# A change to a kernel

A Trainium2 kernel in Tile for eight cores. Each change is traced through the code before it is run; then its result is given, and at the end why.

## The inputs

From the reference program:

~~~python
kernel_name = 'mk_adaln_ffn_d1_seqx_r8_f92179'
_drawn_inputs = setup_float32
def setup_float32(seed: int=0):
    np.random.seed(seed)
    _w = jnp.asarray
    def _rec_inputs():
        import jax
        import jax.numpy as jnp
        _rk = jax.random.key(0)
        x = 7.22e-05 + 1 * jax.random.normal(jax.random.fold_in(_rk, 1), (16, 128, 256), jnp.float32)
        _lenS = 128 - jax.random.randint(jax.random.fold_in(_rk, 7), (16,), 0, max(1, 128 // 4) + 1, jnp.int32)
        _lenS2 = 128 - jax.random.randint(jax.random.fold_in(_rk, 8), (16,), 0, max(1, 128 // 4) + 1, jnp.int32)
        cond_2048 = jax.random.bernoulli(jax.random.fold_in(_rk, 11), 0.5063, (16, 256)).astype(jnp.float32)
        return (x, cond_2048)
    x, cond_2048 = _rec_inputs()
    def _L0_cond_setup():
        import jax, jax.numpy as jnp
        import numpy as np
        NH = 8
        NEG = -1e+30
        key = jax.random.key(0)
        k1, k2, k3, k4 = jax.random.split(key, 4)
        B, D, T = (4, 128, 256)
        x = jax.random.normal(k1, (B, D, T), dtype=jnp.float32)
        mask = jax.random.randint(k2, (B, T), 0, 2).astype(jnp.float32)
        lim = float(np.sqrt(6.0 / (D + D)))
        Wq = jax.random.uniform(k3, (D, D), dtype=jnp.float32, minval=-lim, maxval=lim)
        Wo = jax.random.uniform(k4, (D, D), dtype=jnp.float32, minval=-lim, maxval=lim)
        return {'x': x, 'mask': mask, 'Wq': Wq, 'Wo': Wo}
    _L0_cond_all = _L0_cond_setup()
    _L0_cond_in = {k: v for k, v in _L0_cond_all.items() if k in ('Wq', 'Wo')}
    del _L0_cond_all
    def _L0_ffn_setup():
        import jax, jax.numpy as jnp
        import numpy as np
        B, S, H, I, E = (2, 256, 256, 176, 8)
        TOP_K = 2
        key = jax.random.key(0)
        k0, k1, k2, k3, k4 = jax.random.split(key, 5)
        scale = float(np.sqrt(2.0 / (H + I)))
        return {'hidden_states': jax.random.normal(k0, (B, S, H), dtype=jnp.float32), 'router_w': jax.random.normal(k1, (E, H), dtype=jnp.float32) * H ** (-0.5), 'gate_w': jax.random.normal(k2, (E, I, H), dtype=jnp.float32) * scale, 'up_w': jax.random.normal(k3, (E, I, H), dtype=jnp.float32) * scale, 'down_w': jax.random.normal(k4, (E, H, I), dtype=jnp.float32) * scale}
    _L0_ffn_all = _L0_ffn_setup()
    _L0_ffn_in = {k: v for k, v in _L0_ffn_all.items() if k in ('router_w', 'gate_w', 'up_w', 'down_w')}
    del _L0_ffn_all
    return {'x': x, 'cond_2048': cond_2048, 'L0_cond_Wq': _L0_cond_in['Wq'], 'L0_cond_Wo': _L0_cond_in['Wo'], 'L0_ffn_router_w': _L0_ffn_in['router_w'], 'L0_ffn_gate_w': _L0_ffn_in['gate_w'], 'L0_ffn_up_w': _L0_ffn_in['up_w'], 'L0_ffn_down_w': _L0_ffn_in['down_w']}
def setup_float32(seed=0):
    import zlib
    import numpy as np
    out = dict(_drawn_inputs(seed))
    spreads = {}
    factors = {}
    for name, (base, spread) in spreads.items():
        noise = np.random.default_rng([zlib.crc32(name.encode()), seed]).standard_normal(out[name].shape)
        drawn = base * np.exp(spread * noise) if base else spread * noise
        out[name] = jnp.asarray(drawn.astype(out[name].dtype))
    for name, factor in factors.items():
        out[name] = (out[name] * factor).astype(out[name].dtype)
    return out
def setup_inputs():
    return {k: jnp.asarray(v).astype(jnp.bfloat16) for k, v in setup_float32(0).items()}
~~~

## The kernel

This version passes the check below.

~~~python
import concourse.bass as bass
from concourse import mybir
from concourse.masks import make_identity
from concourse.replica_groups import get_cc_xor_peer_info
F32, BF16, U32 = mybir.dt.float32, mybir.dt.bfloat16, mybir.dt.uint32
ACTF = mybir.ActivationFunctionType
ALU = mybir.AluOpType
ET = mybir.EngineType
E, I, H, NH, DK = 8, 176, 256, 8, 16
SAFE = 4 * 75.0
NJ = E * I // 128
def input_shard_spec():
    c = ("core_a", "core_b", "hbm")
    return {"x": (c, None, None), "cond_2048": (c, None)}
def kernel(tc, ins, outs):
    nc = tc.nc
    x, mask = ins["x"], ins["cond_2048"]
    out = outs[0]
    with tc.tile_pool(name="sb", bufs=1) as sb, \
         tc.tile_pool(name="wk", bufs=4) as wk, \
         tc.tile_pool(name="pt", bufs=4) as ptp, \
         tc.tile_pool(name="ps", bufs=1, space=bass.MemoryType.PSUM) as ps, \
         nc.allow_low_precision("bf16 operands"), \
         tc.manual_schedule(engines={ET.PE, ET.Activation, ET.DVE, ET.SP, ET.Pool}):
        xs = sb.tile([128, 2, 256], BF16, name="xs")
        mbc = sb.tile([128, 2, 256], BF16, name="mbc")
        wq = sb.tile([128, 128], BF16, name="wq")
        wo = sb.tile([128, 128], BF16, name="wo")
        rw = sb.tile([E, 256], BF16, name="rw")
        gT = sb.tile([128, 2, E * I], BF16, name="gT")
        uT = sb.tile([128, 2, E * I], BF16, name="uT")
        wdr = sb.tile([128, E, 2, I], BF16, name="wdr")
        wd = sb.tile([128, 2, NJ, E, 16], BF16, name="wd")
        dT = sb.tile([128, NJ, 256], BF16, name="dT")
        ident = sb.tile([128, 128], BF16, name="ident")
        nc.sync.dma_start(out=wq[:], in_=ins["L0_cond_Wq"][:, :])
        nc.scalar.dma_start(out=xs[:, 0, :], in_=x[0, :, :])
        nc.sync.dma_start(out=mbc[:], in_=mask[:, :].partition_broadcast(128))
        nc.sync.dma_start(out=xs[:, 1, :], in_=x[1, :, :])
        nc.sync.dma_start(out=wo[:], in_=ins["L0_cond_Wo"][:, :])
        make_identity(nc, ident[:])
        nc.gpsimd.dma_start(out=rw[:], in_=ins["L0_ffn_router_w"][:, :])
        nc.gpsimd.dma_start(out=wdr[:], in_=ins["L0_ffn_down_w"][:, :, :].rearrange("e (p a) i -> p e a i", a=2))
        iota = sb.tile([128, E, 16], F32, name="iota")
        nc.gpsimd.iota(iota[:], [[1, E], [0, 16]], base=0, channel_multiplier=0, allow_small_or_imprecise_dtypes=True)
        for W, n in ((gT, "gate"), (uT, "up")):
            nc.sync.dma_start_transpose(out=W[:], in_=ins[f"L0_ffn_{n}_w"][:, :, :].rearrange("e i h -> (e i) h"))
        zz = sb.tile([128, 128], BF16, name="zz")
        wqp = sb.tile([128, NH, 32], BF16, name="wqp")
        c128 = sb.tile([128, NH], BF16, name="c128")
        onesb = sb.tile([128, NH], BF16, name="onesb")
        nc.vector.memset(zz[:], 0.0)
        nc.vector.memset(wqp[:], 0.0)
        nc.vector.memset(c128[:], 1.0 / 128)
        nc.vector.memset(onesb[:], 1.0)
        oh = [sb.tile([128, E, 16], BF16, name=f"oh{b}") for b in range(2)]
        for a in range(2):
            nc.gpsimd.tensor_copy(wd[:, a].rearrange("p j e i -> p e j i"), wdr[:, :, a, :].rearrange("p e (i j) -> p e j i", i=16))
        for a in range(2):
            nc.sync.dma_start_transpose(out=dT[:, :, a * 128:(a + 1) * 128], in_=wd[:, a].rearrange("p j e i -> p (j e i)"))
        def bank(k, dt=F32, banks=1):
            n = banks * (512 if dt == F32 else 1024)
            return ps.tile([128, n], dt, name=f"bk{k}_{n}", offset=2048 * k)
        warm = bank(5)
        def warmup(n):
            for _ in range(n):
                nc.tensor.matmul(warm[:, 0:128], lhsT=zz[:], rhs=zz[:], start=True, stop=True, skip_group_check=True)
        T = lambda name, shp, dt=BF16: [sb.tile(shp, dt, name=f"{name}{b}") for b in range(2)]
        xm, nm, nxm, XT, rm = (T(n, s) for n, s in (("xm", [128, 256]), ("nm", [128, 256]), ("nxm", [128, 256]), ("XT", [128, 2, 128]), ("rm", [128, 128])))
        VM, ndl, cx, cT, y = (T(n, s) for n, s in (("VM", [128, 2, NH, 17]), ("ndl", [128, NH]), ("cx", [128, 2, NH, 16]), ("cT", [128, 256]), ("y", [128, 256])))
        wfac = T("wfac", [128, 1], F32)
        qT = [T(f"qT{b}", [128, 256]) for b in range(2)]
        woT = sb.tile([128, 128], BF16, name="woT")
        rT = sb.tile([128, 2, E], BF16, name="rT")
        hgw = lambda g: wqp[:, g * 4:(g + 1) * 4, :].rearrange("p h d -> p (h d)")
        pqs, pvs, pcs, Ps = {}, {}, {}, {}
        def qmm(b, g):
            pqs[b, g] = bank({(0, 0): 7, (0, 1): 4, (1, 0): 7, (1, 1): 6}[b, g])
            nc.tensor.matmul(pqs[b, g][:, 0:256], lhsT=hgw(g), rhs=xs[:, b, :], start=True, stop=True)
        def qcp(b, g):
            nc.vector.tensor_tensor(out=qT[b][g][:], in0=pqs[b, g][:, 0:256], in1=mbc[:, b, :], op=ALU.mult)
        def xmul(b):
            nc.vector.tensor_tensor(out=xm[b][:], in0=xs[:, b, :], in1=mbc[:, b, :], op=ALU.mult)
        def vmm(b):
            pv = bank(6 + b)[:, 0:272].rearrange("p (k h c) -> p k h c", k=2, c=17)
            for k in range(2):
                ks = slice(k * 128, (k + 1) * 128)
                nc.tensor.matmul(pv[:, k, :, 0:16], lhsT=xm[b][:, ks], rhs=wqp[:, :, 0:16], start=True, stop=True, skip_group_check=True)
                nc.tensor.matmul(pv[:, k, :, 16], lhsT=mbc[:, b, ks], rhs=c128[:], start=True, stop=True, skip_group_check=True)
            pvs[b] = pv
        def vcp(b):
            nc.vector.tensor_copy(VM[b][:], pvs[b])
        def uniform(b):
            junk = wk.tile([128, 256], BF16, name="junk")
            nx = wk.tile([128, 1], F32, name="nx")
            nd = wk.tile([128, 1], F32, name="nd")
            nc.vector.scalar_tensor_tensor(out=junk[:], in0=mbc[:, b, :], scalar=1.0, in1=xs[:, b, :], op0=ALU.subtract, op1=ALU.mult, accum_out=nx[:])
            nc.vector.tensor_scalar(out=nm[b][:], in0=mbc[:, b, :], scalar1=1.0, scalar2=None, op0=ALU.subtract, op1=ALU.add, accum_out=nd[:])
            nc.vector.tensor_scalar(out=nxm[b][:], in0=nm[b][:], scalar1=nx[:, 0:1], scalar2=None, op0=ALU.mult)
            nc.vector.tensor_scalar(out=ndl[b][:], in0=onesb[:], scalar1=nd[:, 0:1], scalar2=1.0 / 128, op0=ALU.mult, op1=ALU.mult)
        def smm(b, h2):
            g, hl = h2 // 2, (h2 % 2) * 2
            pS = bank(2 * (h2 % 2), banks=2)
            for k in range(2):
                for d in range(2):
                    r = 32 * (hl + d)
                    nc.tensor.matmul(pS[:, d * 512 + k * 256:d * 512 + (k + 1) * 256], lhsT=qT[b][g][r:r + 32, k * 128:(k + 1) * 128],
                                     rhs=qT[b][g][r:r + 32, :], start=True, stop=True)
            Ps[b, h2] = pS
        def ex(b, h2, split=False):
            P = ptp.tile([128, 2, 2, 256], BF16, name="P")
            s = Ps[b, h2][:].rearrange("p (d k q) -> p d k q", d=2, k=2)
            if split:
                for k in range(2):
                    nc.scalar.activation(P[:, :, k, :], s[:, :, k, :], ACTF.Exp, scale=0.25)
            else:
                nc.scalar.activation(P[:], s, ACTF.Exp, scale=0.25)
            Ps[b, h2] = P
        def ctx(b, h2):
            if h2 == 0:
                pcs[b] = bank(4)[:].rearrange("p (a f) -> p a f", a=2)[:, :, 0:136].rearrange("p a (h c) -> p a h c", c=17)
            for d in range(2):
                h = h2 * 2 + d
                for qt in range(2):
                    for k in range(2):
                        nc.tensor.matmul(pcs[b][:, qt, h, :], lhsT=Ps[b, h2][:, d, k, qt * 128:(qt + 1) * 128], rhs=VM[b][:, k, h, :],
                                         start=(h == 0 and qt == 0 and k == 0), stop=False, skip_group_check=True)
        bad = sb.tile([128, 2], BF16, name="bad")
        flag = sb.tile([1, 1], mybir.dt.int32, name="flag")
        sqn = sb.tile([128, 2, 2 * NH], F32, name="sqn")
        def norms(b):
            sq = wk.tile([128, 2 * NH, 16], BF16, name="sq")
            v = VM[b][:, :, :, 0:16].rearrange("p k h c -> p (k h) c")
            nc.vector.tensor_tensor(out=sq[:], in0=v, in1=v, op=ALU.mult)
            nc.vector.tensor_reduce(out=sqn[:, b, :], in_=sq[:], axis=mybir.AxisListType.X, op=ALU.add)
        def check():
            ok = wk.tile([128, 4 * NH], F32, name="ok")
            nc.vector.tensor_scalar(out=ok[:], in0=sqn[:].rearrange("p b n -> p (b n)"), scalar1=SAFE, scalar2=None, op0=ALU.is_le, op1=ALU.add, accum_out=bad[:, 0:1])
            pf = bank(7)
            nc.tensor.matmul(pf[0:1, 0:1], lhsT=bad[:, 0:1], rhs=onesb[:, 0:1], start=True, stop=True)
            nc.vector.tensor_copy(flag[:], pf[0:1, 0:1])
        def exact():
            big = wk.tile([128, 256], BF16, name="big")
            vu = wk.tile([128, 2, 128], BF16, name="vu")
            nmx = wk.tile([128, 2], F32, name="nmx")
            den = wk.tile([128, 2], F32, name="den")
            qh = wk.tile([32, 256], BF16, name="qh")
            rdn = wk.tile([128, 2, 1], F32, name="rdn")
            cxs = wk.tile([128, 2, 128], BF16, name="cxs")
            P = wk.tile([128, 2, 256], BF16, name="Pe")
            PT = wk.tile([128, 4, 128], BF16, name="PTe")
            for b in range(2):
                nc.vector.tensor_scalar(out=big[:], in0=mbc[:, b, :], scalar1=1.0, scalar2=4.0e30 / 128, op0=ALU.subtract, op1=ALU.mult)
                pv = bank(7)
                for k in range(2):
                    nc.tensor.matmul(pv[:, k * 128:(k + 1) * 128], lhsT=xs[:, b, k * 128:(k + 1) * 128], rhs=wqp[:, :, 0:16], start=(k == 0), stop=(k == 1), skip_group_check=True)
                nc.vector.tensor_copy(vu[:].rearrange("p k f -> p (k f)"), pv[:, 0:256])
                with tc.For_i(0, NH, 1) as h:
                    pq = bank(6)
                    nc.tensor.matmul(pq[0:32, 0:256], lhsT=wqp[:, bass.ds(h, 1), :].rearrange("p o c -> p (o c)"), rhs=xs[:, b, :], start=True, stop=True)
                    nc.vector.tensor_tensor(out=qh[:], in0=pq[0:32, 0:256], in1=mbc[0:32, b, :], op=ALU.mult)
                    pS = bank(2)
                    for qt in range(2):
                        qs = slice(qt * 128, (qt + 1) * 128)
                        nc.tensor.matmul(pS[:, qt * 256:(qt + 1) * 256], lhsT=mbc[:, b, qs], rhs=big[:], start=(qt == 0), stop=False, skip_group_check=True)
                        nc.tensor.matmul(pS[:, qt * 256:(qt + 1) * 256], lhsT=qh[:, qs], rhs=qh[:], start=False, stop=(qt == 1), skip_group_check=True)
                    s = pS[:].rearrange("p (a k) -> p a k", a=2)
                    nc.vector.tensor_reduce(out=nmx[:], in_=s, axis=mybir.AxisListType.X, op=ALU.max, negate=True)
                    nc.vector.tensor_scalar(out=nmx[:], in0=nmx[:], scalar1=0.25, scalar2=None, op0=ALU.mult)
                    for qt in range(2):
                        nc.scalar.activation(P[:, qt, :], s[:, qt, :], ACTF.Exp, scale=0.25, bias=nmx[:, qt:qt + 1], accum_out=den[:, qt:qt + 1])
                    pT = bank(3, BF16)
                    for n in range(4):
                        nc.tensor.transpose(pT[:, n * 128:(n + 1) * 128], P[:, n // 2, (n % 2) * 128:(n % 2 + 1) * 128], ident[:])
                    nc.vector.tensor_copy(PT[:].rearrange("p n q -> p (n q)"), pT[:, 0:512])
                    pc = bank(7)
                    for n in range(4):
                        nc.tensor.matmul(pc[:, (n // 2) * 16:(n // 2 + 1) * 16], lhsT=PT[:, n, :], rhs=vu[:, n % 2, bass.ds(h * 16, 16)], start=(n % 2 == 0), stop=(n % 2 == 1), skip_group_check=True)
                    nc.vector.reciprocal(rdn[:, :, 0], den[:])
                    nc.vector.tensor_tensor(out=cxs[:, :, bass.ds(h * 16, 16)], in0=pc[:, 0:32].rearrange("p (a c) -> p a c", a=2), in1=rdn[:].to_broadcast([128, 2, 16]), op=ALU.mult)
                if b == 0:
                    for qt in range(2):
                        nc.tensor.matmul(pcs[0][:, qt, :, 0:16], lhsT=ident[:], rhs=cxs[:, qt].rearrange("p (h c) -> p h c", c=16), start=(qt == 0), stop=False, skip_group_check=True)
                        nc.tensor.matmul(pcs[0][:, qt, :, 16], lhsT=ident[:], rhs=onesb[:], start=False, stop=(qt == 1), skip_group_check=True)
                else:
                    pT = bank(3, BF16)
                    for qt in range(2):
                        nc.tensor.transpose(pT[:, qt * 128:(qt + 1) * 128], cxs[:, qt], ident[:])
                    nc.vector.tensor_copy(nxm[1][:], pT[:, 0:256])
                    nc.vector.tensor_copy(wq1[:].rearrange("p h c -> p (h c)"), ident[:])
                    nc.vector.memset(nm[1][:], 1.0)
                    nc.vector.memset(ndl[1][:], 1.0 / 128)
                    nc.vector.memset(VM[1][:], 0.0)
                    nc.vector.memset(Ps[1, 0][:], 0.0)
                    for g in range(2):
                        nc.vector.memset(qT[1][g][:], 0.0)
        wq1 = sb.tile([128, NH, 16], BF16, name="wq1")
        def init(b):
            for qt in range(2):
                qs = slice(qt * 128, (qt + 1) * 128)
                nc.tensor.matmul(pcs[b][:, qt, :, 0:16], lhsT=nxm[b][:, qs], rhs=wq1[:] if b else wqp[:, :, 0:16], start=False, stop=False, skip_group_check=True)
                nc.tensor.matmul(pcs[b][:, qt, :, 16], lhsT=nm[b][:, qs], rhs=ndl[b][:], start=False, stop=False, skip_group_check=True)
        rcs = {}
        def recip(b):
            rcs[b] = wk.tile([128, 2, NH, 1], F32, name="rc")
            nc.vector.reciprocal(rcs[b][:], pcs[b][:, :, :, 16:17])
        def norm(b):
            nc.vector.tensor_tensor(out=cx[b][:], in0=pcs[b][:, :, :, 0:16], in1=rcs[b][:].to_broadcast([128, 2, NH, 16]), op=ALU.mult)
        pr, v8s, pms, pTs = {}, {}, {}, {}
        M = T("M", [128, E])
        def rproj(b):
            pm = bank(3 if b else 6)[:, 0:8]
            for qt in range(2):
                nc.tensor.matmul(pm, lhsT=cx[b][:, qt].rearrange("p h c -> p (h c)"), rhs=rT[:, qt, :], start=(qt == 0), stop=(qt == 1))
            pms[b] = pm
        def rmcopy(b):
            nc.vector.tensor_copy(M[b][:], pms[b])
        def ctrans(b):
            pT = bank(4 if b else 7, BF16)
            for qt in range(2):
                nc.tensor.transpose(pT[:, qt * 128:(qt + 1) * 128], cx[b][:, qt].rearrange("p h c -> p (h c)"), ident[:])
            pTs[b] = pT
        def ctcopy(b):
            nc.vector.tensor_copy(cT[b][:], pTs[b][:, 0:256])
        def rlog(b):
            pr[b] = bank(3 if b else 5)[:, 0:8]
            nc.tensor.matmul(pr[b], lhsT=woT[:], rhs=M[b][:], start=True, stop=True)
            v8s[b] = wk.tile([128, 8], F32, name="v8")
        def rmax(b):
            nc.vector.max(out=v8s[b][:], in_=pr[b])
        def rarg(b):
            i8 = wk.tile([128, 8], U32, name="i8")
            nc.vector.max_index(out=i8[:], in_max=v8s[b][:], in_values=pr[b])
            i8s[b] = i8
        def onehot(b):
            nc.vector.scalar_tensor_tensor(out=oh[b][:].rearrange("p e o -> p (e o)"), in0=iota[:].rearrange("p e o -> p (e o)"), scalar=i8s[b][:, 0:1], in1=wfac[b][:, 0:1].to_broadcast([128, 128]), op0=ALU.is_equal, op1=ALU.mult)
        def oproj(b):
            pXs[b] = bank(4 if b else 6)[:, 0:256]
            for tt in range(2):
                nc.tensor.matmul(pXs[b][:, tt * 128:(tt + 1) * 128], lhsT=cT[b][:, tt * 128:(tt + 1) * 128], rhs=woT[:], start=True, stop=True, skip_group_check=True)
        def ocopy(b):
            o = XT[b][:].rearrange("p a e -> p (a e)")
            if b:
                nc.scalar.copy(o, pXs[b])
            else:
                nc.vector.tensor_copy(o, pXs[b])
        def rmask(b):
            pOs[b] = bank(3 if b else 5, BF16)
            nc.tensor.transpose(pOs[b][:, 0:128], oh[b][:].rearrange("p e o -> p (e o)"), ident[:])
        def mcopy(b):
            nc.vector.tensor_copy(rm[b][:], pOs[b][:, 0:128])
        pXs, pOs, dzs, i8s = {}, {}, {}, {}
        def gap(b):
            dzs[b] = wk.tile([128, 1], F32, name="dz")
            nc.vector.tensor_tensor(out=dzs[b][:], in0=v8s[b][:, 0:1], in1=v8s[b][:, 1:2], op=ALU.subtract)
        ths = {}
        def tweight(b):
            ths[b] = wk.tile([128, 1], F32, name="th")
            nc.scalar.activation(ths[b][:], dzs[b][:], ACTF.Tanh, scale=0.5)
        def weight(b):
            nc.vector.tensor_scalar(out=wfac[b][:], in0=ths[b][:], scalar1=1.0, scalar2=0.5, op0=ALU.add, op1=ALU.mult)
        CH = [list(range(j, min(j + 2, NJ))) for j in range(0, NJ, 2)]
        gus, acts, pys = {}, {}, {}
        def gu(b, c):
            kg, ku = (((7, 7), (6, 6), (0, 0), (1, 1), (2, 2), (7, 7)), ((6, 6), (0, 0), (1, 1), (2, 2), (3, 0), (7, 1)))[b][c]
            if kg == ku:
                t = bank(kg)
                gus[b, c] = [t[:, s * 256:(s + 1) * 256].rearrange("p (n t) -> p n t", t=128) for s in range(2)]
            else:
                gus[b, c] = [bank(k)[:, 0:256].rearrange("p (n t) -> p n t", t=128) for k in (kg, ku)]
            for d, j in enumerate(CH[c]):
                for tt in range(2):
                    for s, W in ((0, gT), (1, uT)):
                        nc.tensor.matmul(gus[b, c][s][:, d, :], lhsT=W[:, tt].rearrange("p (n j) -> p j n", j=NJ)[:, j, :], rhs=XT[b][:, tt, :],
                                         start=(d == 0 and tt == 0 and (s == 0 or kg != ku)), stop=(s == 1 and tt == 1), skip_group_check=True)
        ts, ums = {}, {}
        def silu(b, c):
            n = len(CH[c])
            ts[b, c] = wk.tile([128, 2, 128], BF16, name="t")
            nc.scalar.activation(ts[b, c][:, 0:n], gus[b, c][0][:, 0:n], ACTF.Silu)
        def tanh(b, c):
            n = len(CH[c])
            ts[b, c] = wk.tile([128, 2, 128], BF16, name="t")
            nc.scalar.activation(ts[b, c][:, 0:n], gus[b, c][0][:, 0:n], ACTF.Tanh, scale=0.5)
        def half(b, c):
            n = len(CH[c])
            s = wk.tile([128, 2, 128], BF16, name="s")
            nc.vector.scalar_tensor_tensor(out=s[:, 0:n], in0=ts[b, c][:, 0:n], scalar=1.0, in1=gus[b, c][0][:, 0:n], op0=ALU.add, op1=ALU.mult)
            ts[b, c] = s
        def um(b, c, f=1.0):
            n = len(CH[c])
            ums[b, c] = wk.tile([128, 2, 128], BF16, name="um")
            m = rm[b][:].rearrange("p (o t) -> p o t", o=1).to_broadcast([128, n, 128])
            if f == 1.0:
                nc.vector.tensor_tensor(out=ums[b, c][:, 0:n], in0=gus[b, c][1][:, 0:n], in1=m, op=ALU.mult)
            else:
                nc.vector.scalar_tensor_tensor(out=ums[b, c][:, 0:n], in0=gus[b, c][1][:, 0:n], scalar=f, in1=m, op0=ALU.mult, op1=ALU.mult)
        def mul(b, c, eng=None):
            n = len(CH[c])
            a = acts[b, c] = wk.tile([128, 2, 128], BF16, name="a")
            (eng or nc.vector).tensor_tensor(out=a[:, 0:n], in0=ts[b, c][:, 0:n], in1=ums[b, c][:, 0:n], op=ALU.mult)
        def resid(b):
            xv = xs[:, b, :].rearrange("p (q a) -> p a q", a=2)
            pys[b] = [bank(k) for k in ((4, 6) if b else (5,))]
            for q, t in enumerate(pys[b]):
                for a in range(2):
                    w = 128 // len(pys[b])
                    nc.tensor.matmul(t[:, a * w:(a + 1) * w], lhsT=ident[:], rhs=xv[:, a, q * w:(q + 1) * w], start=(a == 0), stop=False, skip_group_check=True)
        def down(b, c):
            for d, j in enumerate(CH[c]):
                for q, t in enumerate(pys[b]):
                    w = 128 // len(pys[b])
                    nc.tensor.matmul(t[:, 0:2 * w], lhsT=acts[b, c][:, d, :], rhs=dT[:, j, :].rearrange("p (a q) -> p a q", a=2)[:, :, q * w:(q + 1) * w],
                                     start=False, stop=(j == NJ - 1), skip_group_check=True)
        def fin(b):
            for q, t in enumerate(pys[b]):
                w = 128 // len(pys[b])
                yv = y[b][:].rearrange("p (q a) -> p a q", a=2)[:, :, q * w:(q + 1) * w]
                pv = t[:, 0:2 * w].rearrange("p (a q) -> p a q", a=2)
                if b and q == 0:
                    nc.vector.tensor_copy(yv, pv)
                else:
                    nc.scalar.copy(yv, pv)
        warmup(18)
        pw = bank(6, BF16)
        nc.tensor.transpose(pw[:, 0:128], wq[:], ident[:])
        nc.vector.tensor_copy(wqp[:, :, 0:16], pw[:, 0:128].rearrange("p (h d) -> p h d", h=NH))
        nc.gpsimd.tensor_copy(wq1[:], wqp[:, :, 0:16])
        warmup(5)
        qmm(0, 0)
        qmm(0, 1)
        warmup(4)
        qcp(0, 0)
        xmul(0)
        smm(0, 0)
        ex(0, 0, True)
        qcp(0, 1)
        vmm(0)
        smm(0, 1)
        ex(0, 1)
        vcp(0)
        xmul(1)
        qmm(1, 0)
        qcp(1, 0)
        vmm(1)
        vcp(1)
        smm(0, 2)
        ex(0, 2)
        qmm(1, 1)
        norms(0)
        norms(1)
        qcp(1, 1)
        check()
        ctx(0, 0)
        smm(0, 3)
        ex(0, 3)
        uniform(0)
        ctx(0, 1)
        init(0)
        pw = bank(6, BF16)
        nc.tensor.transpose(pw[:, 0:128], wo[:], ident[:])
        for tt in range(2):
            nc.tensor.transpose(pw[:, 128 + tt * 8:136 + tt * 8], rw[:, tt * 128:(tt + 1) * 128], ident[0:E, 0:E])
        nc.vector.tensor_copy(woT[:], pw[:, 0:128])
        nc.vector.tensor_copy(rT[:], pw[:, 128:144].rearrange("p (g e) -> p g e", g=2))
        smm(1, 0)
        ex(1, 0)
        ctx(0, 2)
        warmup(6)
        ctx(0, 3)
        _, (fv,) = nc.values_load_multi_w_load_instructions(flag[0:1, 0:1], engines=[ET.PE, ET.Activation, ET.DVE, ET.Pool, ET.SP], min_val=0, max_val=4096, skip_runtime_bounds_check_because="a count of at most 4096")
        with tc.If(fv < 128 * 4 * NH, preferred_fallthrough_block=False):
            exact()
        recip(0)
        norm(0)
        smm(1, 1)
        ex(1, 1)
        uniform(1)
        warmup(4)
        smm(1, 2)
        ex(1, 2)
        rproj(0)
        ctrans(0)
        rmcopy(0)
        ctcopy(0)
        ctx(1, 0)
        init(1)
        rlog(0)
        rmax(0)
        gap(0)
        tweight(0)
        oproj(0)
        ocopy(0)
        rarg(0)
        weight(0)
        onehot(0)
        smm(1, 3)
        ex(1, 3)
        ctx(1, 1)
        gu(0, 0)
        tanh(0, 0)
        rmask(0)
        mcopy(0)
        gu(0, 1)
        tanh(0, 1)
        ctx(1, 2)
        ctx(1, 3)
        um(0, 0, 0.5)
        recip(1)
        gu(0, 2)
        silu(0, 2)
        norm(1)
        half(0, 0)
        mul(0, 0, nc.gpsimd)
        gu(0, 3)
        um(0, 1, 0.5)
        rproj(1)
        ctrans(1)
        rmcopy(1)
        ctcopy(1)
        half(0, 1)
        mul(0, 1, nc.gpsimd)
        gu(0, 4)
        silu(0, 3)
        rlog(1)
        oproj(1)
        ocopy(1)
        rmax(1)
        um(0, 2)
        mul(0, 2, nc.gpsimd)
        gap(1)
        rarg(1)
        tweight(1)
        weight(1)
        silu(0, 4)
        gu(0, 5)
        silu(0, 5)
        um(0, 3)
        mul(0, 3, nc.gpsimd)
        resid(0)
        down(0, 0)
        onehot(1)
        um(0, 4)
        mul(0, 4, nc.gpsimd)
        gu(1, 0)
        um(0, 5)
        mul(0, 5, nc.gpsimd)
        down(0, 1)
        rmask(1)
        mcopy(1)
        silu(1, 0)
        recv = [sb.tile([128, 8, 256], BF16, name=f"recv{b}") for b in range(2)]
        ov = out[:, :, :].rearrange("(r b) p t -> b p r t", r=8)
        GR = ((1, 6), (6, 8))
        def send(b):
            for arm in tc.SwitchCoreId([ET.Pool, ET.SP], n=128):
                r = arm.logical % 8
                if r:
                    info = get_cc_xor_peer_info(arm.logical, r, node_id_4=arm.node_id_4)
                    slot = cc.sems[2 * b + (r >= GR[1][0])]
                    for hs in (slice(0, 128), slice(128, 256)):
                        cc.remote_dma(recv[b][:, r, hs], y[b][:, hs], remote_sem=slot, pid=info.peer_pid, routing_id=info.peer_routing_id,
                                      dma_engine_mask=info.peer_dma_mask)
                else:
                    cnt = [2 * sum(bin(get_cc_xor_peer_info(arm.logical + q, q, node_id_4=arm.node_id_4).peer_dma_mask).count("1") for q in range(*g)) for g in GR]
                    if b == 0:
                        cc.wait_entry_barrier(synchronizes=[recv[0][:], recv[1][:]])
                    nc.sync.dma_start(out=ov[b, :, 0], in_=y[b][:])
                    for g in range(2):
                        rs = slice(*GR[g])
                        cc.wait_inc(cc.sems[2 * b + g], cnt[g], acquire=[recv[b][:, rs]])
                        nc.sync.dma_start(out=ov[b, :, rs], in_=recv[b][:, rs])
        with tc.collective(replica_groups=[list(range(8))], shared_outs=[recv[0][:], recv[1][:]], sems=4) as cc:
            um(1, 0)
            mul(1, 0)
            gu(1, 1)
            silu(1, 1)
            um(1, 1)
            down(0, 2)
            gu(1, 2)
            silu(1, 2)
            mul(1, 1)
            um(1, 2)
            mul(1, 2, nc.gpsimd)
            down(0, 3)
            down(0, 4)
            gu(1, 3)
            down(0, 5)
            silu(1, 3)
            fin(0)
            send(0)
            um(1, 3)
            gu(1, 4)
            silu(1, 4)
            um(1, 4)
            mul(1, 3)
            resid(1)
            down(1, 0)
            gu(1, 5)
            silu(1, 5)
            mul(1, 4)
            um(1, 5)
            mul(1, 5)
            down(1, 1)
            down(1, 2)
            down(1, 3)
            down(1, 4)
            down(1, 5)
            fin(1)
            send(1)
~~~

## The check

Each version is built for the chip and then run in the instruction-level simulator with its race detector on. The run must end, and the outputs must be finite and agree with the reference within bounds. A version can fail by a data race, a semaphore race, a deadlock, NaN or inf, wrong values, a read of memory that it has not written, or a refusal by the build. The simulator fills memory that was never written with NaN and refuses most reads of bytes that still belong to an earlier tile. Tile gives a tile its slot at its first write; tiles of one tag take their slots in the order in which the code first writes them, while other ready work may be reordered; a deadlock over slots is found when the kernel is built.

## Change 1, to the kernel above

~~~diff
--- before.py
+++ after.py
@@ -47,6 +47,10 @@
             nc.sync.dma_start_transpose(out=W[:], in_=ins[f"L0_ffn_{n}_w"][:, :, :].rearrange("e i h -> (e i) h"))
         zz = sb.tile([128, 128], BF16, name="zz")
         wqp = sb.tile([128, NH, 32], BF16, name="wqp")
+        hsel = sb.tile([128, 4], BF16, name="hsel")
+        nc.vector.memset(hsel[:], 0.0)
+        for n in range(4):
+            nc.vector.memset(hsel[n * 32:(n + 1) * 32, n:n + 1], 1.0)
         c128 = sb.tile([128, NH], BF16, name="c128")
         onesb = sb.tile([128, NH], BF16, name="onesb")
         nc.vector.memset(zz[:], 0.0)
@@ -62,9 +66,9 @@
             n = banks * (512 if dt == F32 else 1024)
             return ps.tile([128, n], dt, name=f"bk{k}_{n}", offset=2048 * k)
         warm = bank(5)
-        def warmup(n):
+        def warmup(n, t=warm):
             for _ in range(n):
-                nc.tensor.matmul(warm[:, 0:128], lhsT=zz[:], rhs=zz[:], start=True, stop=True, skip_group_check=True)
+                nc.tensor.matmul(t[:, 0:128], lhsT=zz[:], rhs=zz[:], start=True, stop=True, skip_group_check=True)
         T = lambda name, shp, dt=BF16: [sb.tile(shp, dt, name=f"{name}{b}") for b in range(2)]
         xm, nm, nxm, XT, rm = (T(n, s) for n, s in (("xm", [128, 256]), ("nm", [128, 256]), ("nxm", [128, 256]), ("XT", [128, 2, 128]), ("rm", [128, 128])))
         VM, ndl, cx, cT, y = (T(n, s) for n, s in (("VM", [128, 2, NH, 17]), ("ndl", [128, NH]), ("cx", [128, 2, NH, 16]), ("cT", [128, 256]), ("y", [128, 256])))
@@ -98,9 +102,9 @@
             nc.vector.tensor_scalar(out=nm[b][:], in0=mbc[:, b, :], scalar1=1.0, scalar2=None, op0=ALU.subtract, op1=ALU.add, accum_out=nd[:])
             nc.vector.tensor_scalar(out=nxm[b][:], in0=nm[b][:], scalar1=nx[:, 0:1], scalar2=None, op0=ALU.mult)
             nc.vector.tensor_scalar(out=ndl[b][:], in0=onesb[:], scalar1=nd[:, 0:1], scalar2=1.0 / 128, op0=ALU.mult, op1=ALU.mult)
-        def smm(b, h2):
+        def smm(b, h2, pS=None):
             g, hl = h2 // 2, (h2 % 2) * 2
-            pS = bank(2 * (h2 % 2), banks=2)
+            pS = pS or bank(2 * (h2 % 2), banks=2)
             for k in range(2):
                 for d in range(2):
                     r = 32 * (hl + d)
@@ -127,16 +131,23 @@
                                          start=(h == 0 and qt == 0 and k == 0), stop=False, skip_group_check=True)
         bad = sb.tile([128, 2], BF16, name="bad")
         flag = sb.tile([1, 1], mybir.dt.int32, name="flag")
-        sqn = sb.tile([128, 2, 2 * NH], F32, name="sqn")
-        def norms(b):
-            sq = wk.tile([128, 2 * NH, 16], BF16, name="sq")
-            v = VM[b][:, :, :, 0:16].rearrange("p k h c -> p (k h) c")
-            nc.vector.tensor_tensor(out=sq[:], in0=v, in1=v, op=ALU.mult)
-            nc.vector.tensor_reduce(out=sqn[:, b, :], in_=sq[:], axis=mybir.AxisListType.X, op=ALU.add)
-        def check():
+        sqT = [[sb.tile([128, 256], BF16, name=f"sqT{b}{g}") for g in range(2)] for b in range(2)]
+        def square(b, g, eng):
+            eng.tensor_tensor(out=sqT[b][g][:], in0=qT[b][g][:], in1=qT[b][g][:], op=ALU.mult)
+        def norms():
+            pns[0] = bank(6)
+            n = 0
+            for b in range(2):
+                for g in range(2):
+                    for k in range(2):
+                        nc.tensor.matmul(pns[0][:, n:n + 4], lhsT=sqT[b][g][:, k * 128:(k + 1) * 128], rhs=hsel[:], start=(n == 0), stop=(n == 28), skip_group_check=True)
+                        n += 4
+        pns = {}
+        def compare():
             ok = wk.tile([128, 4 * NH], F32, name="ok")
-            nc.vector.tensor_scalar(out=ok[:], in0=sqn[:].rearrange("p b n -> p (b n)"), scalar1=SAFE, scalar2=None, op0=ALU.is_le, op1=ALU.add, accum_out=bad[:, 0:1])
-            pf = bank(7)
+            nc.vector.tensor_scalar(out=ok[:], in0=pns[0][:, 0:32], scalar1=SAFE, scalar2=None, op0=ALU.is_le, op1=ALU.add, accum_out=bad[:, 0:1])
+        def count():
+            pf = bank(6)
             nc.tensor.matmul(pf[0:1, 0:1], lhsT=bad[:, 0:1], rhs=onesb[:, 0:1], start=True, stop=True)
             nc.vector.tensor_copy(flag[:], pf[0:1, 0:1])
         def exact():
@@ -156,10 +167,10 @@
                     nc.tensor.matmul(pv[:, k * 128:(k + 1) * 128], lhsT=xs[:, b, k * 128:(k + 1) * 128], rhs=wqp[:, :, 0:16], start=(k == 0), stop=(k == 1), skip_group_check=True)
                 nc.vector.tensor_copy(vu[:].rearrange("p k f -> p (k f)"), pv[:, 0:256])
                 with tc.For_i(0, NH, 1) as h:
-                    pq = bank(6)
+                    pq = bank(7)
                     nc.tensor.matmul(pq[0:32, 0:256], lhsT=wqp[:, bass.ds(h, 1), :].rearrange("p o c -> p (o c)"), rhs=xs[:, b, :], start=True, stop=True)
                     nc.vector.tensor_tensor(out=qh[:], in0=pq[0:32, 0:256], in1=mbc[0:32, b, :], op=ALU.mult)
-                    pS = bank(2)
+                    pS = bank(6)
                     for qt in range(2):
                         qs = slice(qt * 128, (qt + 1) * 128)
                         nc.tensor.matmul(pS[:, qt * 256:(qt + 1) * 256], lhsT=mbc[:, b, qs], rhs=big[:], start=(qt == 0), stop=False, skip_group_check=True)
@@ -169,7 +180,7 @@
                     nc.vector.tensor_scalar(out=nmx[:], in0=nmx[:], scalar1=0.25, scalar2=None, op0=ALU.mult)
                     for qt in range(2):
                         nc.scalar.activation(P[:, qt, :], s[:, qt, :], ACTF.Exp, scale=0.25, bias=nmx[:, qt:qt + 1], accum_out=den[:, qt:qt + 1])
-                    pT = bank(3, BF16)
+                    pT = bank(5, BF16)
                     for n in range(4):
                         nc.tensor.transpose(pT[:, n * 128:(n + 1) * 128], P[:, n // 2, (n % 2) * 128:(n % 2 + 1) * 128], ident[:])
                     nc.vector.tensor_copy(PT[:].rearrange("p n q -> p (n q)"), pT[:, 0:512])
@@ -183,7 +194,7 @@
                         nc.tensor.matmul(pcs[0][:, qt, :, 0:16], lhsT=ident[:], rhs=cxs[:, qt].rearrange("p (h c) -> p h c", c=16), start=(qt == 0), stop=False, skip_group_check=True)
                         nc.tensor.matmul(pcs[0][:, qt, :, 16], lhsT=ident[:], rhs=onesb[:], start=False, stop=(qt == 1), skip_group_check=True)
                 else:
-                    pT = bank(3, BF16)
+                    pT = bank(5, BF16)
                     for qt in range(2):
                         nc.tensor.transpose(pT[:, qt * 128:(qt + 1) * 128], cxs[:, qt], ident[:])
                     nc.vector.tensor_copy(nxm[1][:], pT[:, 0:256])
@@ -194,6 +205,7 @@
                     nc.vector.memset(Ps[1, 0][:], 0.0)
                     for g in range(2):
                         nc.vector.memset(qT[1][g][:], 0.0)
+                    smm(1, 1, Ps[1, 1])
         wq1 = sb.tile([128, NH, 16], BF16, name="wq1")
         def init(b):
             for qt in range(2):
@@ -336,47 +348,54 @@
         ex(0, 0, True)
         qcp(0, 1)
         vmm(0)
+        square(0, 0, nc.gpsimd)
+        square(0, 1, nc.gpsimd)
         smm(0, 1)
         ex(0, 1)
         vcp(0)
         xmul(1)
         qmm(1, 0)
         qcp(1, 0)
-        vmm(1)
-        vcp(1)
+        qmm(1, 1)
+        qcp(1, 1)
+        warmup(1)
         smm(0, 2)
         ex(0, 2)
-        qmm(1, 1)
-        norms(0)
-        norms(1)
-        qcp(1, 1)
-        check()
+        square(1, 0, nc.vector)
+        square(1, 1, nc.vector)
         ctx(0, 0)
+        warmup(3)
+        norms()
+        vmm(1)
         smm(0, 3)
         ex(0, 3)
         uniform(0)
+        compare()
+        vcp(1)
         ctx(0, 1)
+        count()
         init(0)
         pw = bank(6, BF16)
         nc.tensor.transpose(pw[:, 0:128], wo[:], ident[:])
         for tt in range(2):
             nc.tensor.transpose(pw[:, 128 + tt * 8:136 + tt * 8], rw[:, tt * 128:(tt + 1) * 128], ident[0:E, 0:E])
-        nc.vector.tensor_copy(woT[:], pw[:, 0:128])
-        nc.vector.tensor_copy(rT[:], pw[:, 128:144].rearrange("p (g e) -> p g e", g=2))
         smm(1, 0)
         ex(1, 0)
         ctx(0, 2)
-        warmup(6)
+        smm(1, 1)
+        nc.vector.tensor_copy(woT[:], pw[:, 0:128])
+        nc.vector.tensor_copy(rT[:], pw[:, 128:144].rearrange("p (g e) -> p g e", g=2))
+        warmup(4)
         ctx(0, 3)
         _, (fv,) = nc.values_load_multi_w_load_instructions(flag[0:1, 0:1], engines=[ET.PE, ET.Activation, ET.DVE, ET.Pool, ET.SP], min_val=0, max_val=4096, skip_runtime_bounds_check_because="a count of at most 4096")
         with tc.If(fv < 128 * 4 * NH, preferred_fallthrough_block=False):
             exact()
         recip(0)
         norm(0)
-        smm(1, 1)
         ex(1, 1)
         uniform(1)
-        warmup(4)
+        warm = bank(5)
+        warmup(4, warm)
         smm(1, 2)
         ex(1, 2)
         rproj(0)
~~~

### Trace

1. The hunks in order.
 - `hsel` [128,4] BF16 is added in `sb`, zeroed, then given ones in four 32-partition blocks.
 - `warmup` takes `t=warm`, the bank 5 tile.
 - `smm` takes an optional `pS`.
 - `sqn` and the old `norms`/`check` give way to four `sqT` tiles [128,256], `square`, `norms` (bank 6), `compare` and `count` (bank 6).
 - In `exact`, `pq` goes from bank 6 to 7, `pS` from 2 to 6, both `pT` from 3 to 5, and `smm(1, 1, Ps[1, 1])` is added.
 - The main sequence is reordered: `qmm(1,1)` and `vmm(1)` swap places, `smm(1,1)` goes ahead of the `If`, the `woT`/`rT` copies go later, and `warm = bank(5)` is made anew.

2. `hsel`. `hsel[n * 32:(n + 1) * 32, n:n + 1]` starts at partitions 0, 32, 64 and 96, one bf16 column at byte 0, 2, 4 or 6. That is aligned to its element in SBUF. The zero fill and the four later fills are all on DVE, and Tile tracks the overlap. The reader is the matmul in `norms`, after all of them.

3. Do `norms` and `compare` keep the count? `qT[b][g]` has 4 heads at 32 rows each. `wqp` is zeroed and filled only in columns 0:16, so rows 16..31 of each head are zero. `hsel` column n therefore sums exactly head n. lhsT is [128,128], rhs [128,4], out [128,4].
 - First trip (b,g,k)=(0,0,0): n=0, `start` true, columns 0:4.
 - Middle trip (1,0,0): n=16, columns 16:20.
 - Last trip (1,1,1): n=28, `stop` true, columns 28:32.
 That fills 32 columns, which is `4 * NH`, and `compare` reads `0:32`.

4. Do trips 2 to 8, with `start` false, add onto old bank 6 contents? The Trainium skill's PSUM page says the first flagged matmul clears the written-bits over the whole 2 KiB bank in the quadrants written, and a later unflagged matmul overwrites where the bit is clear. M=128 covers all quadrants and the columns are disjoint, so every trip overwrites. Closed by `start=(n == 0)`.

5. Does the flag still skip `exact`? Each partition counts up to 32, and 128 partitions give 4096 = `128 * 4 * NH`. Wq is uniform within sqrt(6/256), about 0.153, so its variance is about 0.0078; over 128 terms q has variance about 1 and a head's squared norm is about 16. The bound is 300. bf16 rounding of the squares does not matter at that distance. 32 is exact in bf16 and 4096 in fp32, so `exact()` is traced and built but its branch is not taken.

6. Are the squares written in time and legal? `square(0, 0, nc.gpsimd)` follows `qcp(0,0)`, and `square(0,1,...)` follows `qcp(0,1)`. Both operands are SBUF tiles, so the rule against Pool touching PSUM is kept. Pool is already waiting on `wdr` for the `wd` copies, so these may come late, but nothing they wait for depends on `norms`. `square(1, ...)` on DVE follows `qcp(1,1)`, which now precedes it. All four `sqT` exist before `norms()`.

7. Bank 6 in the new order: `pw` (wq), copied to `wqp`; `vmm(0)`, read by `vcp(0)`; `qmm(1,1)`, read by `qcp(1,1)`; `norms`, read by `compare`; `count`'s `pf`, read into `flag`; `pw` (wo, rw), read into `woT` and `rT`; then `exact`'s `pS`; then `rproj(0)`. Could `pw` be displaced before its delayed copies? Between them stand `smm(1,0)` on banks 0-1, `ex(1,0)`, `ctx(0,2)` on bank 4 and `smm(1,1)` on banks 2-3. None takes bank 6, so the copies read a live tile.

8. Bank 7: `qmm(0,0)` and `qcp(0,0)`; `qmm(1,0)` and `qcp(1,0)`; `vmm(1)` and `vcp(1)`, now separated by `smm(0,3)`, `ex(0,3)`, `uniform(0)` and `compare`. `vcp(1)` comes before `count`, which previously used bank 7 and now uses 6, so `pvs[1]` survives until `vcp(1)`. `xm[1]` is written by `xmul(1)` well before `vmm(1)`, and `VM[1]` is complete before `exact` and `ctx(1,0)`.

9. Banks 0-3: `smm(0,2)` takes 0-1 and `ex(0,2)` reads it before `smm(1,0)`. `smm(0,3)` takes 2-3 and `ex(0,3)` reads it before the early `smm(1,1)`. `qT[1][0]` is ready by `qcp(1,0)`. The result now stays live across the `If` until `ex(1,1)`. Does anything inside displace it? `exact` now uses 7, 6, 5 and 7, plus `pcs[0]` on 4. Banks 2 and 3 are untouched except by `smm(1, 1, Ps[1, 1])`, which writes the same tile. `Ps[1,1]` exists as a PSUM tile at that moment, since `ex(1,1)` comes later. `smm(1,3)` takes 2-3 only after `ex(1,1)`.

10. `pS = pS or bank(...)`: with None a new bank is made; with a tile, ordinary object truth keeps that tile. No printed line gives tiles another truth value.

11. Inside `exact`, trip h=0: `pv` on 7 is copied to `vu` before `pq` takes 7; `pq` is read into `qh` before `pc` takes 7. `pS` on 6 is read by the reduce and both activations before the next trip. `pT` on 5 is copied to `PT`. Trips 3 and 7 repeat this behind the loop's back edge. For b=1 the last `pT` on 5 is read into `nxm[1]`. The new `smm` follows the memsets of `qT[1]`, so its operands are defined.

12. Bank 5: the default `t` is the first `warm`. Its last use is `warmup(4)` before the `If`; `exact` then displaces it with a BF16 tile. Is a dead handle written afterwards? The only later call is `warmup(4, warm)` after `warm = bank(5)`, so it uses the fresh tile. `rlog(0)` takes bank 5 after that. The closing line is the rebind.

13. `P` slots, four: `ex(1,0)` is the fifth write and reuses `P(0,0)`, last read by `ctx(0,0)`. `ex(1,1)` reuses `P(0,1)` after `ctx(0,1)`, and `ex(1,2)` reuses `P(0,2)` after `ctx(0,2)`. All readers precede in code order, so no slot cycle appears. The removed `sq` tag and `sqn` have no remaining reader.

14. Queue cycles: every new wait, such as PE on Pool for `sqT`, DVE on PE for `compare`, PE on DVE for `bad`, points to an instruction earlier in the code. With each queue in code order no ring of waits can form. The collective and its semaphores are untouched.

15. Weighing: no fault was found. The riskiest access is `ex(1,1)` reading banks 2-3 across the `If`; it is closed by the moves to `bank(6)` and `bank(5, BF16)` in `exact`. The second is the old `warm` handle, closed by `warm = bank(5)`. What remains uncertain is how the builder treats the conditional rewrite of a PSUM tile made outside the block; `pcs[0]` is rewritten that way in the same branch. The forecast is a pass.

Verdict before the run: it passes the check (chance of passing: 87 in 100).

### Result

The version passed the check.

## Why change 1 passed

A near version deadlocked:

~~~text
concourse.bass_interp.DeadlockException: Deadlock detected!
Tile bk6_512_398 (needed by I-371, BassTileConditionalBlock from kernel.py::389) is waiting for a slot of tag 'offset=12288 bytes=2048 bufs=1 align_bytes=32' of pool 'ps' (bufs=1); all of that tag's slots are held by bk6_1024_328.
If the tiles on a line above must be live at the same time, raise bufs= for their tag or give some of them another tag.
If tiles on the same bytes must be live at the same time, give one of them other bytes, for example with offset= or a larger ring window.
[cut]
~~~

From that version to this one (the hunks that bear on the fault; 3 others are left out):

~~~diff
--- before.py
+++ after.py
@@ -168,8 +168,8 @@
                 nc.vector.tensor_copy(vu[:].rearrange("p k f -> p (k f)"), pv[:, 0:256])
                 with tc.For_i(0, NH, 1) as h:
-                    pq = bank(6)
+                    pq = bank(7)
                     nc.tensor.matmul(pq[0:32, 0:256], lhsT=wqp[:, bass.ds(h, 1), :].rearrange("p o c -> p (o c)"), rhs=xs[:, b, :], start=True, stop=True)
                     nc.vector.tensor_tensor(out=qh[:], in0=pq[0:32, 0:256], in1=mbc[0:32, b, :], op=ALU.mult)
-                    pS = bank(2)
+                    pS = bank(6)
                     for qt in range(2):
                         qs = slice(qt * 128, (qt + 1) * 128)
@@ -384,4 +384,6 @@
         ctx(0, 2)
         smm(1, 1)
+        nc.vector.tensor_copy(woT[:], pw[:, 0:128])
+        nc.vector.tensor_copy(rT[:], pw[:, 128:144].rearrange("p (g e) -> p g e", g=2))
         warmup(4)
         ctx(0, 3)
@@ -391,9 +393,8 @@
         recip(0)
         norm(0)
-        nc.vector.tensor_copy(woT[:], pw[:, 0:128])
-        nc.vector.tensor_copy(rT[:], pw[:, 128:144].rearrange("p (g e) -> p g e", g=2))
         ex(1, 1)
         uniform(1)
-        warmup(4)
+        warm = bank(5)
+        warmup(4, warm)
         smm(1, 2)
         ex(1, 2)
~~~

The easiest place to break was PSUM bank 6 across `tc.If`. `pw = bank(6, BF16)` receives the transposes of `wo` and `rw`, and its readers are the copies into `woT` and `rT`. `exact()` also takes bank 6.

The near version had those copies after `norm(0)`, behind the `If`, while `exact()` took `pq = bank(6)` inside it. The message fits: `bk6_512_398`, needed by I-371, a `BassTileConditionalBlock`, waits for the one slot held by `bk6_1024_328`. The 1024-element name is a BF16 bank: only the two `pw` tiles take bank 6 as BF16, and later tiles reuse the bank after the first, so the holder is the second. The 512-element one is F32 and is needed by the block, where `pq` is the tile on bank 6. The block could not start until the copies released `pw`, and the copies came after the block.

The rule comes from the message: with `bufs=1` and each queue in code order, as `manual_schedule` keeps it here, a tile cannot take bytes whose holder is released only by work that must come after it. In this version both copies precede the `If`, so bank 6 is free at the block. The two bank moves without the move of the copies would not have cured this, since `pS` then takes `bank(6)` inside the block; that mix is not run.

The early `smm(1, 1)` likewise keeps banks 2-3 until `ex(1, 1)` after the block. The near version's `pS = bank(2)` would likely have met the same wait next (not run); in this version `pS` on bank 6 and `pT` on bank 5 avoid it. In the kernel before the change both copies and the later place of `smm(1, 1)` protected these banks.

On a chip. No chip run of this version is shown, and a pass in the simulator leaves that open.

The trace in hindsight. The forecast was right. Step 7 decided it: it lists `exact`'s `pS` after `pw` on bank 6 and shows that no user of that bank stands between the transposes and the moved copies. Step 9 closed the same kind of risk on banks 2-3. Step 15 ranked that one first, while the near run stopped on bank 6.

Step 10 rested on a guess about the truth value of a tile, and step 15 left open the rewrite of an outside PSUM tile in the conditional; the result settles that the build accepts both. Since 4096 < 4096 is false, the arithmetic inside `exact()` is not run.

To carry over. When work is moved across a conditional block in a kernel with one-slot PSUM banks, list every bank the block takes for a new tile and check that each tile holding one of them has its last use, read or write, before the block.
